# A change to a kernel

A Trainium2 kernel in raw Bass. Each change is traced through the code before it is run; then its result is given, and at the end why.

## The inputs

From the reference program:

~~~python
kernel_name = 'mk_xattn_ffn_d1_seqx_r4_61b588'
~~~

The reference program's inputs, by name, type and shape:

~~~text
x: float32 [4, 1024, 256]
ctx_1024: float32 [4, 77, 256]
fside_Bx16_0: float32 [4, 16]
L0_xattn_ln1_w: float32 [256]
L0_xattn_ln1_b: float32 [256]
L0_xattn_ln2_w: float32 [256]
L0_xattn_ln2_b: float32 [256]
L0_xattn_Wq: float32 [256, 1024]
L0_xattn_Wkv: float32 [256, 2048]
L0_xattn_Wout: float32 [1024, 256]
L0_ffn_Wr: float32 [256, 9]
L0_ffn_Wg: float32 [9, 256, 704]
L0_ffn_Wu: float32 [9, 256, 704]
L0_ffn_Wd: float32 [9, 704, 256]
~~~

## The kernel

This version passes the check below. Parts that the changes do not touch are left out, as marked.

~~~python
import math
from contextlib import ExitStack
import concourse.bass as bass
from concourse import mybir
F32 = mybir.dt.float32
F32R = mybir.dt.float32r
F16 = mybir.dt.float16
I32 = mybir.dt.int32
U32 = mybir.dt.uint32
ALU = mybir.AluOpType
ACT = mybir.ActivationFunctionType
AX_X = mybir.AxisListType.X
P = 128
B, S, D = 4, 1024, 256
M, H, DH = 77, 16, 64
INNER = H * DH
E, FI = 9, 704
KT = D // P
T = B * S // P
# ... lines 20 to 27 stand in the diff
BM = B * M
CR = (BM + P - 1) // P
EPS = 1e-5
QK_SCALE = float(DH) ** -0.5
BATCH_ROWS = [[(max(r * P, b * M) - r * P, min(r * P + P, b * M + M) - r * P, b)
               for b in range(B) if max(r * P, b * M) < min(r * P + P, b * M + M)] for r in range(CR)]
# ... lines 34 to 40 stand in the diff
VALS_FROM = 4
STORE_HEADS = 4
STORE_BUFFERS = 4
LATE_VALS = 4
IDLE = (24, 28)
# ... lines 46 to 48 left out
PT_GROUPS = [(c, min(c + 4, KC)) for c in range(0, KC, 4)]
NG = len(PT_GROUPS)
W = 256
WB = W // P
REGION = B * S + W
MAX_TILES = B * S // W
EARLY = 3
EARLY_ROWS = EARLY * W
EARLY_SEEN = 27
NP = 2 * B * S // W - EARLY
# ... lines 59 to 64 left out
GATE, TOKEN = D, D + 1
ROW = D + 2
FC = (FI + P - 1) // P
# ... lines 68 to 72 left out
WCOLS = GUCOLS + FC * D
PIECES = [(n * FI, (n + 1) * FI) for n in range(2 * KT)] + [(GUCOLS, WCOLS - D), (WCOLS - D, WCOLS)]
# ... lines 75 to 96 left out
def program(nc, x, ctx_rows, fside, ln1_w, ln1_b, ln2_w, ln2_b, wq, wkv, wout, wr, wg, wu, wd, wout_turned, out):
    valmat_dram = nc.dram_tensor("valmat_dram", (B, H, M, DE), F32).ap()
    expert_in = nc.dram_tensor("expert_in", (ROWS, ROW), F32).ap()
    with ExitStack() as ctx:
        def sem(name):
            return ctx.enter_context(nc.semaphore(name))
        def sb(name, shape, dt=F32, on=ctx):
            return on.enter_context(nc.sbuf_tensor(name, shape, dt))
# ... lines 105 to 111 left out
        res1 = sb("res1", [P, WB, D], F32, late)
        late.close()
        xs = sb("xs", [P, T * D])
        wout_from = T * D - PAIRS * DE
        wout_sb = xs[:, wout_from:].rearrange("p (c n) -> p c n", c=PAIRS)
        v_from = wout_from - PAIRS * BM
        v_whole = xs[:, v_from:v_from + PAIRS * P * (CR - 1)].rearrange("p (r c n) -> p r c n", r=CR - 1, c=PAIRS)
        v_last = xs[:, v_from + PAIRS * P * (CR - 1):wout_from].rearrange("p (c n) -> p c n", c=PAIRS)
        v_t = [v_whole[:, r] for r in range(CR - 1)] + [v_last]
        ident = sb("ident", [P, P])
        ones = sb("ones", [P, P])
        before = sb("before", [P, P], F16)
# ... lines 124 to 129 left out
        expert_ids = sb("expert_ids", [P, E])
        region_start = sb("region_start", [P, E])
        picks_sum = sb("picks_sum", [P, E], F16)
        next_row = sb("next_row", [P, E])
        tile_ids = sb("tile_ids", [P, NP])
# ... lines 135 to 141 stand in the diff
        tail_row = sb("tail_row", [P, E], I32)
        fresh = sb("fresh", [P, NP], I32)
        most_id = sb("most_id", [P, 8], U32)
        most = sb("most", [P, E])
        xn = [sb(f"xn{i}", [P, 2, ROW]) for i in range(4)]
# ... lines 147 to 170 left out
        seen = sb("seen", [P, E], F32, rows_on)
        top_seen = sb("top_seen", [P, 8], F32, rows_on)
        att = ExitStack()
        zn = [sb(f"zn{i}", [P, D], F32, att) for i in range(2)]
        zn_t = [[sb(f"zn_t{i}_{n}", [P, KT, P], F32R, att) for n in ("hi", "lo")] for i in range(2)]
# ... lines 176 to 182 stand in the diff
        wkv_hi = sb("wkv_hi", [P, KT, 2 * INNER], F32R, prep)
        wkv_lo = sb("wkv_lo", [P, KT, 2 * INNER], F32R, prep)
        wq_sb = sb("wq_sb", [P, PAIRS, D], F32, prep)
        wq_gap = sb("wq_gap", [P, PAIRS, D], F32, prep)
        ln2_rows = sb("ln2_rows", [P, 2, D], F32, prep)
        wq_const = sb("wq_const", [P, PAIRS], F32, prep)
        c_sb = sb("c_sb", [P, CR, D], F32, prep)
        c_t = sb("c_t", [P, KT, BM], F32, prep)
        wout_t = sb("wout_t", [P, KT, INNER], F32, prep)
        prep.close()
        keymat = [sb(f"keymat_{n}", [P, B, KT * HKE], F32R, att) for n in ("hi", "lo")]
        prep = ExitStack()
        wq_head = sb("wq_head", [P, PAIRS, 2, D], F32, prep)
        k_head = sb("k_head", [P, PAIRS, 2, BM], F32, prep)
# ... lines 197 to 202 left out
        side_row = sb("side_row", [1, B * H], F32, early)
        c_parts = [sb(f"c_{n}", [P, KT, BM], F32R, early) for n in ("hi", "lo")]
        ln_cols = sb("ln_cols", [P, 2, KT], F32, early)
        side = sb("side", [P, B, H], F32, early)
        side_scale = sb("side_scale", [P, B, H], F32, early)
        side_shift = sb("side_shift", [P, B, H], F32, early)
        early.close()
        val_st = [sb(f"val_st{i}", [P, STORE_HEADS, DE], F32, prep) for i in range(STORE_BUFFERS)]
# ... lines 211 to 225 stand in the diff
        tok_t = [[sb(f"tok_t{i}_{n}", [P, KT, W], F32R, ffn) for n in ("hi", "lo")] for i in range(2)]
        sb("line_gap0", [P, 16], F32, ffn)
        wgt_hi = [sb("wgt_hi0", [P, WCOLS], F32R, ffn)]
        wgt_lo = [sb("wgt_lo0", [P, WCOLS], F32R, ffn)]
# ... lines 230 to 234 left out
        res = [sb("res0", [P, WB, D], F32, ffn), res1]
# ... lines 236 to 291 left out
        x_loaded = [sem(f"x_loaded{i}") for i in range(len(X_PARTS))]
# ... lines 293 to 326 left out
        prep_made = sem("prep_made")
# ... lines 328 to 337 left out
        valmat_loaded = sem("valmat_loaded")
# ... lines 339 to 410 left out
        PREP = PREP_V + PAIRS + 1
        router_bank = bank[(PREP - 1) % 4]
# ... lines 413 to 418 left out
        STATS_AT = 2 * TB
# ... lines 420 to 445 left out
        def staging(n):
            return val_st[n % STORE_BUFFERS] if n < SOON_STORES else late_st[n - SOON_STORES]
        def stored_before(n):
            return sum(16 * len(BATCH_PARTS[store_place(i)[1]]) for i in range(n % STORE_BUFFERS, n, STORE_BUFFERS))
        def context_rows(r):
            return min(P, BM - r * P)
        def key_place(m):
            return m // KT, m % KT
# ... lines 454 to 460 stand in the diff
            return [(P, c0, c1)]
        def turned_bank(t, g, rows, m0, m1):
            return banks[0:rows, 3 + (t * NG + g) % 2, m0 * P:m1 * P].rearrange("p (c n) -> p c n", n=P)
        def val_banks(m):
            first = 2 * (m % 2) if m < SOON_VALS else 3 + 3 * (m % 2)
            return banks[:, first:first + 2, 0:DE]
        def late_vals(s):
            return range(SOON_VALS + s * LATE_VALS, min(SOON_VALS + (s + 1) * LATE_VALS, VALS))
        def result_bank(t, a):
            if t == NT - 1 and a:
                return bank[7 - t % 2][:, 0:D]
            return bank[6 + t % 2][:, a * D:(a + 1) * D]
        block = ctx.enter_context(nc.Block())
        @block.sync
        def _(sp):
            rows = ctx_rows.rearrange("b k d -> (b k) d")
            whole = (CR - 1) * P
            sp.dma_start(c_sb[:, 0:CR - 1, :], rows[0:whole].rearrange("(r p) d -> p r d", p=P)).then_inc(ctx_loaded, 16)
            sp.dma_start(c_sb[0:BM - whole, CR - 1, :], rows[whole:]).then_inc(ctx_loaded, 16)
            for i, v in enumerate((ln1_w, ln1_b)):
                sp.dma_start(ln_rows[i * KT:(i + 1) * KT, :], v.rearrange("(k p) -> k p", p=P)).then_inc(small_loaded, 16)
            sp.dma_start(side_row[:], fside.rearrange("b h -> (b h)").unsqueeze(0)).then_inc(small_loaded, 16)
# ... lines 483 to 485 left out
            for i, v in enumerate((ln2_w, ln2_b)):
                sp.dma_start(ln2_rows[:, i, :], v.unsqueeze(0).to_broadcast([P, D])).then_inc(ln2_loaded, 16)
            sp.dma_start(wr_sb[:, :, 0:E], wr.rearrange("(k p) e -> p k e", p=P)).then_inc(wr_loaded, 16)
            sp.dma_start(wq_sb[:], wq).then_inc(wq_loaded, 16)
            sp.dma_start(wout_t[:], wout_turned.rearrange("(k p) c -> p k c", p=P)).then_inc(wout_turned_loaded, 16)
            sp.dma_start(wout_sb[:, :, 0:D], wout.rearrange("(c p) n -> p c n", p=P)).then_inc(wout_loaded, 16)
            tokens = x.rearrange("b (t p) d -> p (b t) d", p=P)
            def load_x(i):
                t0, t1 = X_PARTS[i]
                sp.dma_start(xs[:, t0 * D:t1 * D].rearrange("p (t d) -> p t d", d=D),
# ... lines 496 to 498 left out
            def store_vals(n):
                group, r = store_place(n)
                heads = slice(group * STORE_HEADS, (group + 1) * STORE_HEADS)
# ... lines 502 to 509 left out
            for n in range(SOON_STORES, SOON_STORES + STORE_BUFFERS):
                sp.wait_ge(val_stored[n % STORE_BUFFERS], stored_before(n))
            def store_sums(t0, t1, stored=sums_stored):
                sp.wait_ge(att_added, t1)
                sp.dma_start(out[t0 * P:t1 * P, :].rearrange("(t p) d -> p t d", p=P),
# ... lines 515 to 523 stand in the diff
            for n in range(STORES, STORES + STORE_BUFFERS):
                sp.wait_ge(val_stored[n % STORE_BUFFERS], stored_before(n))
            sp.wait_ge(valmat_loaded, VAL_LOAD)
            load_x(2)
            load_valmat(1)
# ... lines 529 to 534 left out
            sp.dma_start(out[B * S:, :].rearrange("(a p) d -> p a d", p=P), blank[:, :, 0:D]).then_inc(sums_stored, 16)
            for b in range(2, B):
                sp.wait_ge(valmat_loaded, b * VAL_LOAD)
                if b == 2:
                    store_sums(0, TB)
                sp.wait_ge(att_done, (b - 1) * TB)
                load_valmat(b)
            for b in range(1, B - 1):
                store_sums(b * TB, (b + 1) * TB)
            def load_gate_up(e, to, loaded, needed=None):
                gate, up = (w[bass.ds(e, 1), :, :].rearrange("a (k p) f -> p (a k) f", p=P) for w in (wg, wu))
                to = gate_up_of(to)
                sp.dma_start(to[:, :, 0:FI], gate, cond=needed).then_inc(loaded, 16)
                sp.dma_start(to[:, :, FI:FI + FHALF], up[:, :, FULL:FI], cond=needed).then_inc(loaded, 16)
                sp.dma_start(to[:, :, FI + FHALF:GU], up[:, :, 0:FULL], cond=needed).then_inc(loaded, 16)
            def load_down(e, to, loaded, needed=None):
                rows = wd[bass.ds(e, 1), :, :].rearrange("a f n -> (a f) n")
                to = down_of(to)
                sp.dma_start(to[:, 0:FC - 1, :], rows[0:FULL, :].rearrange("(c p) n -> p c n", p=P), cond=needed).then_inc(loaded, 16)
                for n in range(2):
                    sp.dma_start(to[n * FHALF:(n + 1) * FHALF, FC - 1, :], rows[FULL:FI, :], cond=needed).then_inc(loaded, 16)
# ... lines 556 to 572 left out
            def load_pair_gate_up(pair):
                e, to, needed = pair_place(pair)
                load_gate_up(e, to, wgu_loaded[pair % WEIGHT_SLOTS], needed)
            def load_pair_down(pair):
                e, to, needed = pair_place(pair)
# ... lines 578 to 584 left out
            sp.wait_ge(sums_stored, 16 * B)
# ... lines 586 to 654 left out
        def _(pool):
            nc.gpsimd.memset(ident[:], 0.0).then_inc(consts_zero, 1)
            nc.gpsimd.memset(ones[:], 1.0).then_inc(consts_zero, 1)
# ... lines 658 to 660 left out
            nc.gpsimd.memset(wr_sb[:, :, E:], 0.0).then_inc(consts_zero, 1)
# ... lines 662 to 665 left out
            nc.gpsimd.affine_select(out=before_f, in_=ones[:], compare_op=ALU.is_gt, fill=0.0, base=0,
                                    pattern=[[1, P]], channel_multiplier=-1).then_inc(consts_made, 1)
            for to, step, n in ((expert_ids, 1, E), (region_start, REGION, E), (picks_sum, REGION // P, E), (tile_ids, 1, NP)):
                nc.gpsimd.iota(to[:], pattern=[[step, n]], base=0, channel_multiplier=0,
# ... lines 670 to 674 left out
            for to, first in ((tile_steps, 0), (half_steps, P)):
                nc.gpsimd.iota(to[:], pattern=[[W, MAX_TILES]], base=first, channel_multiplier=0,
                               allow_small_or_imprecise_dtypes=True).then_inc(consts_made, 1)
            for to, first, n in ((token_ids[:], 0, T), (blank[:, :, TOKEN], B * S, WB)):
                nc.gpsimd.iota(to, pattern=[[P, n]], base=first, channel_multiplier=1,
# ... lines 680 to 682 left out
            nc.gpsimd.tensor_copy(ones_h[:], ones[:]).then_inc(consts_made, 1)
# ... lines 684 to 689 left out
            for c0, c1 in WQ_PARTS:
                nc.gpsimd.tensor_tensor(wq_gap[:, c0:c1, :], wq_sb[:, c0:c1, :],
                                        ln2_rows[:, 1, :].unsqueeze(1).to_broadcast([P, c1 - c0, D]), ALU.mult).then_inc(wq_gap_made, 1)
            pool.wait_ge(wq_gap_made, len(WQ_PARTS))
            for c0, c1 in WQ_PARTS:
                nc.gpsimd.tensor_tensor(wq_sb[:, c0:c1, :], wq_sb[:, c0:c1, :],
                                        ln2_rows[:, 0, :].unsqueeze(1).to_broadcast([P, c1 - c0, D]), ALU.mult).then_inc(wq_scaled, 1)
            pool.wait_ge(consts_made, 10)
            X_CHAIN = 13
# ... lines 699 to 705 stand in the diff
                nc.gpsimd.tensor_tensor(mean, x_stats[:, own, 1], x_stats[:, own, 4], ALU.add).then_inc(x_chain, 1)
                pool.wait_ge(x_chain, done + 2)
                nc.gpsimd.tensor_tensor(odd, odd, odd, ALU.mult).then_inc(x_chain, 1)
                nc.gpsimd.tensor_scalar(var, var, 4.0 / D, None, ALU.mult).then_inc(x_chain, 1)
                pool.wait_ge(x_chain, done + 5)
                nc.gpsimd.tensor_tensor(var, var, odd, ALU.add).then_inc(x_chain, 1)
            def x_root(b, part):
                cols = slice(b * TB + part * TB // 2, b * TB + (part + 1) * TB // 2)
                done = b * X_CHAIN + 6 + 2 * part
                pool.wait_ge(x_chain, done)
                nc.gpsimd.tensor_scalar(x_var[:, cols], x_var[:, cols], (1.0 + EPS) / 4, EPS * EPS, ALU.mult, ALU.add).then_inc(x_chain, 1)
                pool.wait_ge(x_chain, done + 1)
                nc.gpsimd.tensor_tensor(x_rstd[:, cols], x_var[:, cols], minus_half[:, 0:TB // 2], ALU.pow).then_inc(x_chain, 1)
            def x_offset(b):
                own = slice(b * TB, (b + 1) * TB)
                done = b * X_CHAIN + 10
                mean, off, dev, var, rstd = (z[:, own] for z in (x_mean, x_off, x_dev, x_var, x_rstd))
                pool.wait_ge(x_chain, done)
                nc.gpsimd.tensor_tensor(off, mean, rstd, ALU.mult).then_inc(x_chain, 1)
                nc.gpsimd.tensor_tensor(dev, var, rstd, ALU.mult).then_inc(x_chain, 1)
                pool.wait_ge(x_chain, done + 2)
                nc.gpsimd.tensor_scalar(off, off, -0.5, 1.0, ALU.mult, ALU.add).then_inc(x_off_made, 1)
                nc.gpsimd.tensor_scalar(mean, mean, 0.5, None, ALU.mult).then_inc(x_chain, 1)
            def x_lacks(b):
                own = slice(b * TB, (b + 1) * TB)
                pool.wait_ge(x_chain, b * X_CHAIN + X_CHAIN)
                nc.gpsimd.tensor_tensor(x_mean[:, own], x_dev[:, own], x_mean[:, own], ALU.subtract).then_inc(x_lack_begun, 1)
# ... lines 733 to 735 left out
                nc.gpsimd.tensor_tensor(x_lack[:, own, :], x_mean[:, own].unsqueeze(2).to_broadcast([P, TB, E]),
                                        wr_sum[:, 0:E].unsqueeze(1).to_broadcast([P, TB, E]), ALU.mult).then_inc(x_lack_made, 1)
# ... lines 738 to 747 left out
            def second_row(t, c):
                row = xn[c % 4]
                nc.gpsimd.tensor_copy(row[:, 1, 0:D], row[:, 0, 0:D]).then_inc(rows_made, 1)
                nc.gpsimd.tensor_copy(row[:, :, TOKEN], token_ids[:, bass.ds(t, 1)].to_broadcast([P, 2])).then_inc(rows_made, 1)
# ... lines 752 to 763 left out
            def gate_sum(t, c):
                pool.wait_ge(gap_exp_done, t + 1)
                nc.gpsimd.tensor_tensor(gate_den[c % 2][:], gap_exp[c % 2][:], ones[:, 0:1], ALU.add).then_inc(gate_den_made, 1)
# ... lines 767 to 838 left out
            pool.wait_ge(sums_stored, 16 * (B + 1))
# ... lines 840 to 846 left out
        def _(act):
            def round_kv(pieces):
                for i in pieces:
                    act.wait_ge(wkv_loaded[i], 16)
                    nc.scalar.activation(wkv_hi[:, :, KV_PIECES[i]], wkv_sb[:, :, KV_PIECES[i]], ACT.Copy).then_inc(wkv_hi_made, 1)
            act.wait_ge(consts_zero, 7)
            nc.scalar.activation(wq_head[:].rearrange("p c i n -> p (c i) n"),
                                 ones[:, 0:1].unsqueeze(1).to_broadcast([P, H, D]), ACT.Copy, scale=1.0 / D).then_inc(halves_filled, 1)
# ... lines 855 to 860 left out
            nc.scalar.activation(c_parts[0][:, 0, :], c_t[:, 0, :], ACT.Copy).then_inc(ctx_hi, 1)
            act.wait_ge(dve_turned, 1)
            nc.scalar.activation(c_parts[0][:, 1, :], c_t[:, 1, :], ACT.Copy).then_inc(ctx_hi, 1)
            round_kv(range(1, len(KV_PIECES)))
            def move_values(c):
                act.wait_ge(prep_made, PREP_V + c + 1)
                src = prep_bank(PREP_V + c)
                nc.scalar.activation(v_whole[:, :, c, :], src[:, 0:(CR - 1) * P].rearrange("p (r n) -> p r n", n=P), ACT.Copy)
                nc.scalar.activation(v_last[:, c, :], src[:, (CR - 1) * P:BM], ACT.Copy).then_inc(prep_moved, 1)
            def query_consts(g):
                act.wait_ge(wq_gap_made, g + 1)
                for c in range(*WQ_PARTS[g]):
                    ins = nc.scalar.activation(wq_gap[:, c, :], wq_gap[:, c, :], ACT.Copy, scale=1.0 / D, accum_out=wq_const[:, c:c + 1])
                ins.then_inc(wq_const_made, 1)
            def query_head(c):
                g = next(i for i, (c0, c1) in enumerate(WQ_PARTS) if c < c1)
                act.wait_ge(wq_scaled, g + 1)
                act.wait_ge(wq_const_made, g + 1)
                for i in range(2):
                    rows = slice(i * DH, (i + 1) * DH)
                    ins = nc.scalar.activation(wq_head[rows, c, i, :], wq_sb[rows, c, :], ACT.Identity, bias=wq_const[rows, c:c + 1])
                ins.then_inc(heads_made, 1)
            for c in range(PAIRS):
                move_values(c)
                if c in CONST_AT:
                    query_consts(CONST_AT.index(c))
            act.wait_ge(halves_filled, 1)
# ... lines 888 to 895 stand in the diff
            act.wait_ge(heads_made, PAIRS)
# ... lines 897 to 903 stand in the diff
                rows = context_rows(store_place(n)[1])
                act.wait_ge(val_made, m + 1)
                if n >= STORE_BUFFERS:
                    act.wait_ge(val_stored[n % STORE_BUFFERS], stored_before(n))
                nc.scalar.activation(staging(n)[0:rows, 2 * c:2 * c + 2, :], val_banks(m)[0:rows], ACT.Copy).then_inc(val_moved[m % 2], 1)
            def normed_plus_one(t, i):
                act.wait_ge(x_off_made, t // TB + 1)
                nc.scalar.activation(zn[i][:], xs[:, t * D:(t + 1) * D], ACT.Identity,
                                     bias=x_off[:, t:t + 1], scale=x_rstd[:, t:t + 1]).then_inc(zn_ready, 1)
            def turn_move(s, c):
                act.wait_ge(turn_done, s + 2)
                nc.scalar.activation(zn_t[(c + 1) % 2][0][:], bank[5][:, 0:KT * P].rearrange("p (k n) -> p k n", n=P),
                                     ACT.Copy).then_inc(turn_moved, 1)
            for m in range(MATS):
# ... lines 918 to 922 left out
                nc.scalar.activation(keymat[0][:, :, at:at + M], mat_bank(m)[:, 0:BM].rearrange("p (b k) -> p b k", b=B),
                                     ACT.Copy).then_inc(mat_hi, 1)
# ... lines 925 to 932 left out
            def softmax_exp(t, c, i):
                act.wait_ge(row_min_made, t * len(SCORE_BANKS) + i + 1)
                h0, h1 = SCORE_BANKS[i]
                for h in range(h0, h1):
                    ins = nc.scalar.activation(prob[c % 2][:, h * M:(h + 1) * M], bank[i][:, (h - h0) * M:(h - h0 + 1) * M],
                                               ACT.Exp, bias=row_min[c % 2][:, h:h + 1], scale=-1.0,
                                               accum_out=row_sum[c % 2][:, h:h + 1])
                ins.then_inc(exp_done, 1)
            def val_round(b, g):
                act.wait_ge(valmat_loaded, (b + 1) * VAL_LOAD)
                nc.scalar.activation(val_chunk(valmat_hi, b, g), val_chunk(valmat_f, b, g), ACT.Copy).then_inc(valmat_hi_made, 1)
            def prob_round(t, c, g):
                act.wait_ge(prob_turned, t * NG + (g + 1))
                c0, c1 = PT_GROUPS[g]
                for rows, m0, m1 in turned_chunks(c0, c1):
                    ins = nc.scalar.activation(prob_t[c % 2][0][0:rows, m0:m1, :],
                                               turned_bank(c, g, rows, m0 - c0, m1 - c0), ACT.Copy)
                ins.then_inc(prob_moved, 1)
# ... lines 951 to 985 left out
            def tok_move(t):
                act.wait_ge(tok_turned, t + 1)
                nc.scalar.activation(tokens_t(t, 0), turned_tokens(t), ACT.Copy).then_inc(tok_moved, 1)
# ... lines 989 to 993 left out
            def round_pieces(t, u, src):
                act.wait_ge(*weights_loaded(t, True))
                for p0, p1 in PIECES[2 * u:2 * u + 2]:
                    nc.scalar.activation(wgt_hi[half_of(t)][:, p0:p1], src[:, p0:p1], ACT.Copy).then_inc(weights_hi, 1)
            def round_down(t, src):
# ... lines 999 to 1001 left out
                for p0, p1 in PIECES[2 * KT:]:
                    nc.scalar.activation(wgt_hi[half_of(t)][:, p0:p1], src[:, p0:p1], ACT.Copy).then_inc(down_hi, 1)
            def early_round(u):
                if not u:
                    act.wait_ge(early_gu_loaded, WEIGHT_LOADS)
                hi, src = (gate_up_of(w) for w in (wgt_hi[0], spare_wgt))
                for c0, c1 in UNIT_COLS[u]:
                    ins = nc.scalar.activation(hi[:, :, c0:c1], src[:, :, c0:c1], ACT.Copy)
                ins.then_inc(early_hi, 1)
            def early_down_round():
                act.wait_ge(early_d_loaded, WEIGHT_LOADS)
                for p0, p1 in PIECES[2 * KT:]:
                    nc.scalar.activation(wgt_hi[0][:, p0:p1], spare_wgt[:, p0:p1], ACT.Copy).then_inc(early_hi, 1)
# ... lines 1015 to 1025 left out
            def hid_round(t, u):
                q, i = (UNITS_TO[t] + u) % 2, t % 2
                act.wait_ge(hid_made, UNITS_TO[t] + u + 1)
                if u < UNITS - 1:
                    nc.scalar.activation(hid[i][0][:, 2 * u:2 * u + 2, :], hid_f[q][:], ACT.Copy).then_inc(hid_hi, 1)
                else:
                    nc.scalar.activation(hid[i][0][:, FC - 2, :], hid_f[q][:, 0, :], ACT.Copy)
                    nc.scalar.activation(hid[i][0][0:FHALF, FC - 1, :], hid_f[q][0:FHALF, 1, :], ACT.Copy).then_inc(hid_hi, 1)
            def single_hid_round(t):
                i, singles = t % 2, TILES[t][1]
                whole, fifth, half = turned_hid(t)
                act.wait_ge(hid_turned, singles * 2 + 1)
                nc.scalar.activation(hid[i][0][:, 0:FC - 2, 0:P], whole, ACT.Copy).then_inc(hid_hi, 1)
                act.wait_ge(hid_turned, singles * 2 + 2)
                nc.scalar.activation(hid[i][0][:, FC - 2, 0:P], fifth, ACT.Copy)
                nc.scalar.activation(hid[i][0][0:FHALF, FC - 1, 0:P], half, ACT.Copy).then_inc(hid_hi, 1)
# ... lines 1042 to 1050 left out
            def pair_step(t):
                ahead = EARLY - 1 <= t < NT - 1
                src = weights_of(t + 1) if ahead else None
                own = weights_of(t) if t >= EARLY else None
# ... lines 1055 to 1102 left out
            for t in range(2, NT):
                if t == EARLY:
                    act.wait_ge(fresh_ready, 1)
                    act.wait_ge(pads_zeroed, 1)
                    act.wait_ge(sums_stored, 16 * (B + 1))
# ... lines 1108 to 1113 left out
        def _(pe):
# ... lines 1115 to 1124 left out
            nc.tensor.matmul(bank[2][:, P:P + B * H], ones[0:1, :], side_row[:], start=True, stop=True).then_inc(small_turned, 1)
            idle(IDLE[0])
            pe.wait_ge(ctx_normed, 1)
            for k in range(KT):
                for r in range(CR):
                    rows = context_rows(r)
                    mm = nc.tensor.transpose(bank[k][:, r * P:r * P + rows], c_sb[0:rows, r, k * P:(k + 1) * P],
                                             ident[0:rows, 0:rows])
                mm.then_inc(ctx_made, 1)
            idle(IDLE[1])
            pe.wait_ge(ctx_split, KT)
            def turned_kv(to, c):
                for k in range(KT):
                    mm = product(to[:, 0:BM], [w[:, k, c * P:(c + 1) * P] for w in (wkv_hi, wkv_lo)],
                                 [x[:, k, :] for x in c_parts], k == 0, k == KT - 1)
                return mm
            def turned_keys(c):
                pe.wait_ge(wkv_split, 1 if c < PAIRS // 2 else 3)
# ... lines 1143 to 1145 left out
            def turned_values(c):
                pe.wait_ge(wkv_split, 2 if c < PAIRS // 2 else 4)
                turned_kv(fill(PREP_V + c), PAIRS + c).then_inc(prep_made, 1)
# ... lines 1149 to 1152 left out
            for c in range(4, PAIRS):
                turned_keys(c)
                turned_values(c)
            pe.wait_ge(wr_loaded, 16)
            pe.wait_ge(wout_turned_loaded, 16)
# ... lines 1158 to 1167 stand in the diff
                n, c = val_place(m)
                group, r = store_place(n)
                rows = context_rows(r)
                c += group * STORE_PAIRS
                if m < 2:
# ... lines 1173 to 1175 left out
                for i in range(2):
                    half = slice(i * DH, (i + 1) * DH)
                    mm = nc.tensor.matmul(val_banks(m)[0:rows, i, :], v_t[r][half, c, :], wout_sb[half, c, :],
                                          start=True, stop=True)
                mm.then_inc(val_made, 1)
            def turn(s, c):
# ... lines 1182 to 1185 left out
                for k in range(KT):
                    mm = nc.tensor.transpose(bank[5][:, k * P:(k + 1) * P], zn[(c + 1) % 2][:, k * P:(k + 1) * P], ident[:])
                mm.then_inc(turn_done, 1)
            for m in range(MATS):
                h, k = key_place(m)
                if m < 4:
                    pe.wait_ge(keys_moved, PAIRS - 3 + m)
# ... lines 1193 to 1206 left out
            def scores(s, c, i):
                h0, h1 = SCORE_BANKS[i]
                cols = (h1 - h0) * M + (EX if h1 == H else 0)
                for k in range(KT):
                    at = k * HKE + h0 * M
                    mm = product(bank[i][:, 0:cols], [z[:, k, :] for z in zn_t[c % 2]],
                                 [z[:, s // TB, at:at + cols] for z in keymat], k == 0, k == KT - 1)
                return mm
            def turn_probs(t, c, g):
                c0, c1 = PT_GROUPS[g]
                if c * NG + g >= 2:
                    pe.wait_ge(prob_split, t * NG + (g - 1))
                for m in range(c0, c1):
                    n = P if m < KC - 1 else KLAST
                    mm = nc.tensor.transpose(bank[3 + (c * NG + g) % 2][0:n, (m - c0) * P:(m - c0 + 1) * P],
                                             prob[c % 2][:, m * P:m * P + n], ident[:])
                mm.then_inc(prob_turned, 1)
            def tok_turn(t):
# ... lines 1225 to 1230 left out
                for k in range(KT):
                    for a in range(blocks):
                        mm = nc.tensor.transpose(turned_tokens(t)[:, k, a * P:(a + 1) * P], tok[i][:, a, k * P:(k + 1) * P], ident[:])
                mm.then_inc(tok_turned, 1)
# ... lines 1235 to 1242 left out
            def gate_up(t, u, between=None):
# ... lines 1244 to 1248 left out
                for f in range(2 * u, 2 * u + 2):
# ... lines 1250 to 1252 left out
                    for at, col in starts:
                        for k in range(KT):
                            mm = product(unit_banks(t, u)[:, f % 2, at:at + W], [x[:, k, col:col + P] for x in w],
                                         [x[:, k, :] for x in tok_t[i]], k == 0, k == KT - 1)
                mm.then_inc(gu_done, 1)
            def attend(t, c, g):
                pe.wait_ge(prob_split, t * NG + (g + 1))
                half = t // TB % 2
# ... lines 1261 to 1267 stand in the diff
                nc.tensor.matmul(bank[7][:, 16:16 + E], before[:], picks[:], start=True, stop=False)
                mm = nc.tensor.matmul(bank[7][:, 16:16 + E], ones_h[:], picks_sum[:], start=False, stop=True)
                if t == T - 1:
                    nc.tensor.matmul(bank[7][:, 32:32 + E], ones_h[:], picks[:], start=True, stop=False)
                    mm = nc.tensor.matmul(bank[7][:, 32:32 + E], ones_h[:], picks_sum[:], start=False, stop=True)
                mm.then_inc(ranks_done, 1)
            def step(s, c):
# ... lines 1275 to 1307 left out
                if has(s, 2):
                    if c > 2:
                        pe.wait_ge(att_added, s - 2)
                    for g in range(NG):
                        if (s - 2) % TB == 0:
                            pe.wait_ge(valmat_split, (s - 2) // TB * len(VAL_CHUNKS) + 2 + g)
                        mm = attend(s - 2, c - 2, g)
                    mm.then_inc(att_done, 1)
# ... lines 1316 to 1324 left out
            def single_gate_up(t):
# ... lines 1326 to 1329 left out
                for n in range(3):
# ... lines 1331 to 1333 left out
                    to = unit_banks(t, n // 2)[:, n % 2, 0:cols.stop - cols.start]
                    for k in range(KT):
                        mm = product(to, [tokens_t(t, part)[:, k, :] for part in range(2)], [x[:, k, cols] for x in w], k == 0, k == KT - 1)
                    if n:
                        mm.then_inc(gu_done, 1)
            def hid_turn(t):
                whole, fifth, half = turned_hid(t)
                pe.wait_ge(hid_made, UNITS_TO[t] + 2)
                for c in range(FC - 2):
                    mm = nc.tensor.transpose(whole[:, c, :], single_hid[:, c * P:(c + 1) * P], ident[:])
                mm.then_inc(hid_turned, 1)
                nc.tensor.transpose(fifth, single_hid[:, FULL - P:FULL], ident[:])
                nc.tensor.transpose(half, single_hid[:, FULL:FI], ident[:]).then_inc(hid_turned, 1)
            def down(t):
# ... lines 1348 to 1358 left out
                to = [result_bank(t, a) for a in range(blocks)]
# ... lines 1360 to 1363 left out
                def last_inner(a):
                    for x in w:
                        mm = nc.tensor.matmul(to[a], h[a][0][:, FC - 1, :], x[:, FC - 1, :], start=False, stop=x is w[1])
# ... lines 1367 to 1376 left out
                for a in range(blocks):
                    inner(a, 0, FC - 1)
                    mm = last_inner(a)
                mm.then_inc(down_done, 1)
# ... lines 1381 to 1408 left out
        def _(dve):
# ... lines 1410 to 1424 left out
            nc.vector.tensor_copy(side[:].rearrange("p b h -> p (b h)"), bank[2][:, P:P + B * H]).then_inc(small_made, 1)
            dve.wait_ge(ctx_rstd, 1)
            for r in range(CR):
                rows = context_rows(r)
                ins = nc.vector.tensor_scalar(c_sb[0:rows, r, :], c_sb[0:rows, r, :], c_mv[0:rows, r, 0:1], c_rstd[0:rows, r:r + 1],
                                              ALU.subtract, ALU.mult)
            ins.then_inc(ctx_normed, 1)
# ... lines 1432 to 1451 left out
            for c in range(PAIRS):
                dve.wait_ge(keys_made, c + 1)
                for i in range(2):
                    own = slice(i * DH, (i + 1) * DH)
                    other = slice((1 - i) * DH, (2 - i) * DH)
                    keys = bank[4 + c % 4][own, 0:BM].rearrange("p (b k) -> p b k", b=B)
                    for rows, by in ((own, side_scale), (other, side_shift)):
                        ins = nc.vector.tensor_tensor(k_head[rows, c, i, :].rearrange("p (b k) -> p b k", b=B), keys,
                                                      by[own, :, 2 * c + i].unsqueeze(2).to_broadcast([DH, B, M]), ALU.mult)
                ins.then_inc(keys_moved, 1)
            def mat_rest(m):
# ... lines 1463 to 1465 left out
                hi, lo = (z[:, :, at:at + M] for z in keymat)
                src = mat_bank(m)[:, 0:BM].rearrange("p (b k) -> p b k", b=B)
                nc.vector.tensor_tensor(lo, src, hi.bitcast(F32), ALU.subtract).then_inc(mat_lo, 1)
            def token_stats(t0, t1):
                for t in range(t0, t1):
                    dve.wait_ge(x_loaded[next(i for i, part in enumerate(X_PARTS) if t < part[1])], 16)
                    ins = nc.vector.bn_stats(x_stats[:, t, :], xs[:, t * D:(t + 1) * D])
                if t1 % TB == 0:
                    ins.then_inc(x_counted, 1)
# ... lines 1475 to 1484 left out
            for m in range(X_OFF_AT):
                mat_rest(m)
                if m % 2 and m < SOON_VALS:
                    if m % 4 == 3:
                        val_move(m)
                    if m - 1 < X_PARTS[1][1]:
                        token_stats(m - 1, m + 1)
            def zn_rest(s, c):
                dve.wait_ge(turn_moved, s + 2)
                to = zn_t[(c + 1) % 2]
                nc.vector.tensor_tensor(to[1][:], bank[5][:, 0:KT * P].rearrange("p (k n) -> p k n", n=P), to[0][:].bitcast(F32),
                                        ALU.subtract).then_inc(zn_split, 1)
            for m in range(X_OFF_AT, MATS):
                if m == X_OFF_AT:
# ... lines 1499 to 1505 stand in the diff
                    zn_rest(-1, -1)
                mat_rest(m)
            def val_rest(b, g):
                dve.wait_ge(valmat_hi_made, b * len(VAL_CHUNKS) + g + 1)
                nc.vector.tensor_tensor(val_chunk(valmat_lo, b, g), val_chunk(valmat_f, b, g), val_chunk(valmat_hi, b, g).bitcast(F32),
                                        ALU.subtract).then_inc(valmat_split, 1)
            def prob_rest(t, c, g):
                c0, c1 = PT_GROUPS[g]
                dve.wait_ge(prob_moved, t * NG + (g + 1))
                for rows, m0, m1 in turned_chunks(c0, c1):
                    hi, lo = (p[0:rows, m0:m1, :] for p in prob_t[c % 2])
                    ins = nc.vector.tensor_tensor(lo, turned_bank(c, g, rows, m0 - c0, m1 - c0), hi.bitcast(F32), ALU.subtract)
                ins.then_inc(prob_split, 1)
            def add_attention(t):
                dve.wait_ge(att_done, t + 1)
                row = xs[:, bass.ds(t * D, D)]
                nc.vector.tensor_tensor(row, row, bank[6][:, 0:D], ALU.add)
# ... lines 1523 to 1526 left out
            def normalise(t, c):
# ... lines 1528 to 1530 left out
                nc.vector.tensor_scalar(xn[c % 4][:, 0, 0:D], xs[:, bass.ds(t * D, D)], y_mv[:, 0:1], y_rstd[:],
# ... lines 1532 to 1537 left out
            def own_logits(t, c):
# ... lines 1539 to 1541 left out
                dve.wait_ge(x_lack_made, t // TB + 1)
# ... lines 1543 to 1547 left out
            def all_logits(t, c):
# ... lines 1549 to 1552 left out
                nc.vector.tensor_tensor(logits[:], bank[6][:, D:D + E], centre[:], ALU.subtract).then_inc(att_added, 1)
# ... lines 1554 to 1736 left out
            def early_rest(u):
                dve.wait_ge(early_hi, u + 1)
                hi, lo, src = (gate_up_of(w) for w in (wgt_hi[0], wgt_lo[0], spare_wgt))
                for c0, c1 in UNIT_COLS[u]:
                    ins = nc.vector.tensor_tensor(lo[:, :, c0:c1], src[:, :, c0:c1], hi[:, :, c0:c1].bitcast(F32), ALU.subtract)
                ins.then_inc(early_split, 1)
# ... lines 1743 to 1791 left out
            def hid_rest(t, u):
                q = (UNITS_TO[t] + u) % 2
                dve.wait_ge(hid_hi, UNITS_TO[t] + u + 1)
                hi, lo = hid[t % 2]
# ... lines 1796 to 1802 left out
            def single_hid_rest(t):
                hi, lo = hid[t % 2]
                whole, fifth, half = turned_hid(t)
                dve.wait_ge(hid_hi, UNITS_TO[t] + 1)
                nc.vector.tensor_tensor(lo[:, 0:FC - 2, 0:P], whole, hi[:, 0:FC - 2, 0:P].bitcast(F32), ALU.subtract).then_inc(hid_ready, 1)
# ... lines 1808 to 1811 left out
            def pair_step(t):
                src = weights_of(t + 1) if t < NT - 1 else None
                own = weights_of(t) if t >= EARLY else None
# ... lines 1815 to 1881 left out
            dve.wait_ge(sums_stored, 16 * (B + 1))
# ... lines 1883 to 1918 left out
~~~

## The check

Each version is built for the chip and then run in the instruction-level simulator with its race detector on. The run must end, and the outputs must be finite and agree with the reference within bounds. A version can fail by a data race, a semaphore race, a deadlock, NaN or inf, wrong values, a read of memory that it has not written, or a refusal by the build. The simulator fills memory that was never written with NaN and refuses most reads of bytes that still belong to an earlier tile.

## Change 1, to the kernel above

~~~diff
--- before.py
+++ after.py
@@ -20,8 +20,12 @@
 TB = S // P
 HK = H * M
 EX = E + 1
+LINE = 32
+HALF_LINE = LINE // 2
 HKE = HK + EX
-DE = D + EX
+DE = -(-(D + EX) // HALF_LINE) * HALF_LINE
+VX = DE - D
+VAL_ROW = -(-DE // LINE) * LINE
 KC = (HK + P - 1) // P
 KLAST = HK - (KC - 1) * P
 PAIRS = H // 2
@@ -34,7 +38,7 @@
 BATCH_PARTS = [[(i0, i1, b) for r0, r1, b in rows for i0, i1 in ((r0, r1 - (r1 - r0) % 16), (r1 - (r1 - r0) % 16, r1)) if i0 < i1]
                for rows in BATCH_ROWS]
 KV_PIECES = [slice(n * INNER + i * INNER // 2, n * INNER + (i + 1) * INNER // 2) for i in range(2) for n in range(2)]
-X_PARTS = [(0, TB), (TB, TB + 6), (TB + 6, 2 * TB), (2 * TB, 3 * TB), (3 * TB, T)]
+X_PARTS = [(0, TB), (TB, TB + 4), (TB + 4, 2 * TB), (2 * TB, 3 * TB), (3 * TB, T)]
 WQ_PARTS = [(0, PAIRS // 2), (PAIRS // 2, PAIRS)]
 CONST_AT = (3, 5)
 STATS_DONE = 4
@@ -135,7 +139,7 @@
         minus_half = sb("minus_half", [P, T])
         eps = sb("eps", [P, 1])
         euler = sb("euler", [P, 1])
-        wr_sb = sb("wr_sb", [P, KT, EX])
+        wr_sb = sb("wr_sb", [P, KT, VX])
         wr_sum = sb("wr_sum", [P, EX])
         tile_table = sb("tile_table", [P, 3, NP], I32)
         single_table = sb("single_table", [P, 2, NS], I32)
@@ -176,7 +180,6 @@
         x_stats = sb("x_stats", [P, T, 6], F32, att)
         x_mean = sb("x_mean", [P, T], F32, att)
         x_var = sb("x_var", [P, T], F32, att)
-        x_odd = sb("x_odd", [P, T], F32, att)
         x_off = sb("x_off", [P, T], F32, att)
         x_rstd = sb("x_rstd", [P, T], F32, att)
         prep = ExitStack()
@@ -211,15 +214,16 @@
         prep.close()
         prob = [sb(f"prob{i}", [P, HK], F32, att) for i in range(2)]
         prob_t = [[sb(f"prob_t{i}_{n}", [P, KC, P], F32R, att) for n in ("hi", "lo")] for i in range(2)]
+        sb("line_gap", [P, HALF_LINE], F32, att)
         whole = ExitStack()
-        late_f = sb("late_f", [P, 2, KC, DE], F32, whole)
+        late_f = sb("late_f", [P, 2, KC, VAL_ROW], F32, whole)
         whole.close()
-        valmat_hi = sb("valmat_hi", [P, 2, KC, DE], F32R, att)
+        valmat_hi = sb("valmat_hi", [P, 2, KC, VAL_ROW], F32R, att)
         whole = ExitStack()
-        valmat_f = sb("valmat_f", [P, 2, KC, DE], F32, whole)
+        valmat_f = sb("valmat_f", [P, 2, KC, VAL_ROW], F32, whole)
         whole.close()
-        valmat_lo = sb("valmat_lo", [P, 2, KC, DE], F32R, att)
-        late_st = [x[:, 1, i:i + STORE_HEADS, :] for x in (late_f, valmat_f) for i in (0, STORE_HEADS)]
+        valmat_lo = sb("valmat_lo", [P, 2, KC, VAL_ROW], F32R, att)
+        late_st = [x[:, 1, i:i + STORE_HEADS, 0:DE] for x in (late_f, valmat_f) for i in (0, STORE_HEADS)]
         att.close()
         ffn = ExitStack()
         tok = [sb(f"tok{i}", [P, WB, ROW], F32, ffn) for i in range(2)]
@@ -454,7 +458,7 @@
         VAL_CHUNKS = [(0, 3), (3, 6), (6, KC - 1), (KC - 1, KC)]
         def val_chunk(vals, b, g):
             c0, c1 = VAL_CHUNKS[g]
-            return vals[0:P if c1 < KC else KLAST, b % 2, c0:c1, :]
+            return vals[0:P if c1 < KC else KLAST, b % 2, c0:c1, 0:DE]
         def has(s, lag):
             return 0 <= s - lag < T
         def turned_chunks(c0, c1):
@@ -515,9 +519,9 @@
                              xs[:, t0 * D:t1 * D].rearrange("p (t d) -> p t d", d=D)).then_inc(stored, 16)
             def load_valmat(b):
                 rows = valmat_dram[b].rearrange("h k n -> (h k) n")
-                sp.dma_start(valmat_f[:, b % 2, 0:KC - 1, :],
+                sp.dma_start(valmat_f[:, b % 2, 0:KC - 1, 0:DE],
                              rows[0:(KC - 1) * P].rearrange("(c p) n -> p c n", p=P)).then_inc(valmat_loaded, 16)
-                sp.dma_start(valmat_f[0:KLAST, b % 2, KC - 1, :], rows[(KC - 1) * P:]).then_inc(valmat_loaded, 16)
+                sp.dma_start(valmat_f[0:KLAST, b % 2, KC - 1, 0:DE], rows[(KC - 1) * P:]).then_inc(valmat_loaded, 16)
             load_valmat(0)
             for n in range(SOON_STORES, STORES):
                 store_vals(n)
@@ -699,7 +703,7 @@
             def x_variance(b):
                 own = slice(b * TB, (b + 1) * TB)
                 done = b * X_CHAIN
-                mean, odd, var = (z[:, own] for z in (x_mean, x_odd, x_var))
+                mean, odd, var = (z[:, own] for z in (x_mean, x_off, x_var))
                 pool.wait_ge(x_counted, b + 1)
                 nc.gpsimd.tensor_tensor(odd, x_stats[:, own, 4], x_stats[:, own, 1], ALU.subtract).then_inc(x_chain, 1)
                 nc.gpsimd.tensor_tensor(var, x_stats[:, own, 2], x_stats[:, own, 5], ALU.add).then_inc(x_chain, 1)
@@ -888,8 +892,8 @@
             for c in range(PAIRS // 2):
                 query_head(c)
             act.wait_ge(router_made, 1)
-            nc.scalar.activation(wr_sum[:], router_bank[:, PAIRS * EX:(PAIRS + 1) * EX], ACT.Copy)
-            nc.scalar.activation(wout_sb[:, :, D:], router_bank[:, 0:PAIRS * EX].rearrange("p (c e) -> p c e", e=EX), ACT.Copy
+            nc.scalar.activation(wr_sum[:], router_bank[:, PAIRS * VX:PAIRS * VX + EX], ACT.Copy)
+            nc.scalar.activation(wout_sb[:, :, D:], router_bank[:, 0:PAIRS * VX].rearrange("p (c e) -> p c e", e=VX), ACT.Copy
                                  ).then_inc(prep_moved, 1)
             for c in range(PAIRS // 2, PAIRS):
                 query_head(c)
@@ -897,7 +901,7 @@
             def round_router():
                 for k in range(KT):
                     ins = nc.scalar.activation(keymat[0][:, :, k * HKE + HK:(k + 1) * HKE],
-                                               wr_sb[:, k, :].unsqueeze(1).to_broadcast([P, B, EX]), ACT.Copy)
+                                               wr_sb[:, k, 0:EX].unsqueeze(1).to_broadcast([P, B, EX]), ACT.Copy)
                 ins.then_inc(wr_cols_hi, 1)
             def val_move(m):
                 n, c = val_place(m)
@@ -1158,10 +1162,10 @@
             to = fill(PREP - 1)
             for c in range(PAIRS):
                 for k in range(KT):
-                    nc.tensor.matmul(to[:, c * EX:(c + 1) * EX], wout_t[:, k, c * P:(c + 1) * P], wr_sb[:, k, :],
+                    nc.tensor.matmul(to[:, c * VX:(c + 1) * VX], wout_t[:, k, c * P:(c + 1) * P], wr_sb[:, k, :],
                                      start=k == 0, stop=k == KT - 1)
             for k in range(KT):
-                mm = nc.tensor.matmul(to[:, PAIRS * EX:(PAIRS + 1) * EX], ones[:], wr_sb[:, k, :], start=k == 0, stop=k == KT - 1)
+                mm = nc.tensor.matmul(to[:, PAIRS * VX:PAIRS * VX + EX], ones[:], wr_sb[:, k, 0:EX], start=k == 0, stop=k == KT - 1)
             mm.then_inc(router_made, 1)
             pe.wait_ge(wout_loaded, 16)
             def val(m):
@@ -1261,7 +1265,7 @@
                 for m in range(*PT_GROUPS[g]):
                     n = P if m < KC - 1 else KLAST
                     mm = product(bank[6][:, 0:DE], [p[0:n, m, :] for p in prob_t[c % 2]],
-                                 [v[0:n, half, m, :] for v in (valmat_hi, valmat_lo)], m == 0, m == KC - 1)
+                                 [v[0:n, half, m, 0:DE] for v in (valmat_hi, valmat_lo)], m == 0, m == KC - 1)
                 return mm
             def ranks(t):
                 pe.wait_ge(picks_ready, t + 1)
@@ -1499,7 +1503,7 @@
                     dve.wait_ge(wr_cols_hi, 1)
                     for k in range(KT):
                         hi, lo = (z[:, :, k * HKE + HK:(k + 1) * HKE] for z in keymat)
-                        ins = nc.vector.tensor_tensor(lo, wr_sb[:, k, :].unsqueeze(1).to_broadcast([P, B, EX]), hi.bitcast(F32),
+                        ins = nc.vector.tensor_tensor(lo, wr_sb[:, k, 0:EX].unsqueeze(1).to_broadcast([P, B, EX]), hi.bitcast(F32),
                                                       ALU.subtract)
                     ins.then_inc(wr_cols_split, 1)
                 if m == TURN_AT:
~~~

### Trace

1. Hunks in order.
- Constants: LINE=32, HALF_LINE=16, DE 266→272, VX=16, VAL_ROW=288.
- X_PARTS: boundary 14→12.
- wr_sb: 10→16 columns per k.
- x_odd removed.
- line_gap (64 B) added; late_f, valmat_hi, valmat_f, valmat_lo rows 266→288; late_st sliced 0:DE.
- val_chunk and load_valmat sliced 0:DE.
- x_variance: x_off serves as `odd`.
- Router move (ACT), round_router, router matmuls (PE), attend and the wr_cols rest (DVE): new strides or slices.

2. Constants. H=16, M=77: HK=1232, EX=10, D+EX=266. DE = 17·16 = 272, VX = 16, VAL_ROW = 9·32 = 288, KC=10, KLAST=80, PAIRS=8, BM=308, CR=3. valmat_dram also follows DE, so source and destination of `load_valmat` both have 272-wide rows.

3. Does the growing DE push weights onto token tiles inside xs? xs has 8192 columns. `wout_from` = 8192−8·272 = 6016 (was 6064). `v_from` = 6016−8·308 = 3552 (was 3600). Token 13 ends at column 3584, past 3552, so the old boundary 14 would now overlap the values. The new part 1 is tokens 8..11, columns 2048..3071, below 3552. Part 2, tokens 12..15 (3072..4095), is loaded by `load_x(2)` after the waits on all `val_stored` buffers for STORES, so the reads of v_t and wout_sb by `val(m)` are finished. The changed boundary is what closes this.

4. Are tokens 12 and 13 still counted? Loop: m=1 gives token_stats(0,2), m=7 gives (6,8) and increments x_counted, m=11 gives (10,12), and m=13 fails `m - 1 < X_PARTS[1][1]` because 12<12 is false. Tokens 12..15 must come later, where formerly only 14 and 15 did. The lines with the later calls are left out. token_stats finds its semaphore by searching X_PARTS, so each call waits for the right part. No fault can be shown here, and no new cycle: batch 1 already needed part 2 before its x_counted.

5. wr_sb. `memset(wr_sb[:, :, E:], 0.0)` now covers 9..15, and the DMA covers 0..8. All 16 columns are therefore written, by the same two writers as before, and no writer is missing for the new columns. The PE's `wr_loaded` wait is printed. Its ordering after the memset concerned column 9 in the old version too, and the new columns ride on that same instruction.

6. Router bank. Groups write c·16..c·16+15, so 0..127, then the `ones` product writes 128..137. 138 fp32 lie inside a 512-word bank. Each start/stop pair finishes before the next starts, so clearing the bank's bits destroys no open sum, as the Trainium skill's PSUM page describes. ACT reads `PAIRS * VX:PAIRS * VX + EX` = 128:138 into wr_sum[P,10], and 0:128 as [8,16] into wout_sb[:, :, 256:272]. Shapes match, and the additional wout columns become exact zeros.

7. Value matmuls. `val_banks(m)` takes 0:272 of a bank, 1088 B of 2048. `wout_sb[half, c, :]` has 272 columns: 0..255 by DMA, the rest by step 6. val_st also has 272. The extra value columns are zero, hence finite, and the rounding and subtraction keep them zero.

8. Padding. Is any of columns 272..287 of valmat read? `val_chunk`, the two load DMAs, late_st and attend all use 0:DE. In attend, `v[0:n, half, m, 0:DE]` matches `bank[6][:, 0:DE]`. The gaps are never read, so unwritten bytes there do no harm. Bank 6 readers printed use 0:256 and 256:265; the newly written columns 266..271 meet no printed user.

9. Overlay. late_f and valmat_hi share an address, valmat_f and valmat_lo share the next. late_st uses half 1 only, rows 0..3 and 4..7. `load_valmat(0)` and val_round(0) touch half 0, and `load_valmat(1)` follows the full store waits. How does late_st meet val_st? Relative to the start of the second prep: wq_head 16384 B, k_head 19712 B, so val_st starts no earlier than 36096, 4352 B each. prob and prob_t take 30336 B, plus 64 of gap: valmat_hi at 30400, its half 1 at 41920. With nothing else persistent in prep, late_st[0] (41920..46464) meets val_st1 and val_st2, and late_st[1] meets 2 and 3. Old numbers: late_st[0] at 40976..45232 meets old val_st1 (40352..) and val_st2 (44608..), and late_st[1] meets 2 and 3. The pairs that must be ordered are the same, though the printed ACT wait covers only buffer n%4; the remaining ordering lies in left-out lines. On that layout no new pair appears.

10. x_off as `odd`. x_variance writes odd, squares it, and adds it into var as the sixth x_chain increment. x_root waits b·13+6, and x_offset waits b·13+10 before `tensor_tensor(off, ...)`. So every read of the square has completed before off overwrites it. ACT's read waits `x_off_made, t // TB + 1`, after the final off, and other batches use other columns. The chain count 6+4+3 = 13 still equals X_CHAIN. This alias is safe.

11. round_router and the DVE rest now slice `wr_sb[:, k, 0:EX]`, matching the 10 columns of keymat. Without the slice shapes would differ; both uses have it.

12. Space. Attention growth: valmat 2·1760 = 3520, line_gap 64, wr_sb 48, minus x_odd 128, net 3504 B. Printed pieces: keymat 79488, the later buffers 76480, other printed att about 7400, xs 32768, xn 8256, plus constants, give about 206 KB against roughly 208 KiB. Several tensors are left out and the ffn peak is unknown, so the total cannot be formed; this stays the main doubt.

13. Weighing. No printed line shows a fault: shapes agree, new columns are initialised, xs overlap is avoided and the alias is ordered. The riskiest new access is the early token load beside the shifted v region, closed by the `(TB, TB + 4)` boundary. What remains is SBUF space and the unseen stats calls. The forecast is a pass, with a build refusal for space as the likeliest alternative.

Verdict before the run: it passes the check (chance of passing: 76 in 100).

### Result

The version passed the check. It also gave the right result on a Trainium2 chip.

## Why change 1 passed

A near version failed with a data race:

~~~text
RaceCondition: Single-core race (core 0)
WRITE(xs) without proper synchronization with prior op WRITE(xs) that updates x_loaded1 to 16, but this WRITE only waited on x_loaded1 >= 0. The prior op is SDMA packets on HWDGE queue of SP (qSPDynamicHW) engines 0,1,2,3,4,5,6,7,8,9,10,11,12,13,14,15 (#16 on engine 0).
Prior Instruction I-68 :  SP DMACopy out=[dt.float32@xs_set+2048:[[8192, 128], [256, 6], [1, 256]]] in=[dt.float32@in_x_set+262144:[[256, 128], [32768, 6], [1, 256]]] queue=qSPDynamicHW mode=Copy oob_is_err=True cce_op=AluOpType.bypass single_packet=False ant_dge_precooked=True  update:S[x_loaded1]+=16
[cut]
~~~

From that version to this one:

~~~diff
--- before.py
+++ after.py
@@ -39,5 +39,5 @@
                for rows in BATCH_ROWS]
 KV_PIECES = [slice(n * INNER + i * INNER // 2, n * INNER + (i + 1) * INNER // 2) for i in range(2) for n in range(2)]
-X_PARTS = [(0, TB), (TB, TB + 6), (TB + 6, 2 * TB), (2 * TB, 3 * TB), (3 * TB, T)]
+X_PARTS = [(0, TB), (TB, TB + 4), (TB + 4, 2 * TB), (2 * TB, 3 * TB), (3 * TB, T)]
 WQ_PARTS = [(0, PAIRS // 2), (PAIRS // 2, PAIRS)]
 CONST_AT = (3, 5)
~~~

The weak place is the layout inside `xs`. `v_from` is counted down from column 8192: `DE` going from 266 to 272 moves `wout_from` from 6064 to 6016 and `v_from` from 3600 to 3552. With `(TB, TB + 6)`, part 1 of `X_PARTS` holds tokens 8 to 13, columns 2048 to 3583. That cleared 3600 before the change; with the new `DE` it covers 32 columns of the value area. `(TB, TB + 4)` ends part 1 at column 3071, and tokens 12 to 15 go with `load_x(2)`, which follows the waits on every `val_stored` buffer.

The near version has the new `DE` with the old boundary. The message's I-68 writes `xs_set+2048` with `[256, 6]`, ending at column 3583, and a later write to `xs` had waited only for `x_loaded1 >= 0`. That second instruction is cut off; likely it is the ACT write of `v_whole[:, :, c, :]` at c = 0, whose first columns are 3552 to 3679. The printed `move_values` waits on `prep_made` and on no `x_loaded1`.

The deciding rule comes from code and message together: two writers of the same `xs` columns need a wait between them, and the boundary removes the overlap.

The trace in hindsight. The forecast was right, and step 3 decided it: 3584 past 3552 is the overlap the near version reports.

Step 8 is false where it says columns 266 to 271 "meet no printed user". `result_bank` for even t and a = 1 returns `bank[6][:, 256:512]`, which contains them (except t = `NT - 1`). The old product already wrote columns 256 to 265 of that slice. The step's list of bank 6 readers is also short: for odd m from `SOON_VALS` on, `val_banks(m)` is `banks[:, 6:8, 0:DE]`, which `val(m)` writes and `val_move` reads, columns 266 to 271 included.

Step 4 rested on left-out stats calls, step 5 on the left-out ordering around the memset, step 9 on left-out store waits, and step 12 on unprinted tensors. The pass settles for this build that the space fits and that no read of unwritten bytes or race appears; the chip run gave the right result.

To carry over. When a padded width moves a region that is carved backwards from the end of a shared buffer, recompute its start and compare it with the last column of every early load into that buffer.
